# A change to a kernel

A Trainium2 kernel in Tile. Each change is traced through the code before it is run; then its result is given, and at the end why.

## The inputs

From the reference program:

~~~python
kernel_name = 'mk_cond_resid_d2_seqx_r2_223f79'
~~~

The reference program's inputs, by name, type and shape:

~~~text
x: float32 [2, 2048, 512]
itok_B_0_2: int32 [2]
itok_B_0_63: int32 [2]
L0_cond_wi: float32 [5, 512, 2048]
L0_cond_wo: float32 [5, 2048, 512]
L0_cond_swi: float32 [2, 512, 2048]
L0_cond_swo: float32 [2, 2048, 512]
L0_cond_g1: float32 [1536, 512]
L0_cond_g2: float32 [512, 3]
L1_cond_W: float32 [64, 512, 512]
L1_cond_b: float32 [64, 512]
~~~

## The kernel

This version passes the check below. Lines that stand in the diff are not repeated here, as marked.

~~~python
from contextlib import ExitStack
import concourse.bass as bass
import concourse.tile as tile
from concourse import mybir
from concourse.masks import make_identity
from concourse._compat import with_exitstack
F32 = mybir.dt.float32
AF = mybir.ActivationFunctionType
ALU = mybir.AluOpType
AX = mybir.AxisListType
PSUM = bass.MemoryType.PSUM
DRAM = bass.MemoryType.DRAM
P = 128
TB = 1024
TQ = 256
NP = 7
ADD, SUB = ALU.add, ALU.subtract
SLOT_A = {1: 0, 2: 2, 4: 3, 3: 4, 5: 5, 6: 6, 7: 7}
SLOT_B = {1: 0, 2: 2, 3: 3, 4: 4, 5: 5, 6: 6, 7: 7}
@with_exitstack
def cond_resid_kernel(
    ctx: ExitStack,
    tc: tile.TileContext,
    x: bass.AP,
    type_label: bass.AP,
    cat_ids: bass.AP,
    wi: bass.AP,
    wo: bass.AP,
    swi: bass.AP,
    swo: bass.AP,
    g1: bass.AP,
    g2: bass.AP,
    W: bass.AP,
    bvec: bass.AP,
    out: bass.AP,
):
    nc = tc.nc
    B, S, D = x.shape
    E, _, F = wi.shape
    NCAT = W.shape[0]
    NX = g2.shape[1]
    DC = D // P
    NG = F // P // 4
    NBB = S // TB
    NB = B * NBB
# ... lines 46 to 57 stand in the diff
    dram = ctx.enter_context(tc.tile_pool(name="dram", bufs=1, space=DRAM))
    ids = const.tile([1, 2, B], type_label.dtype, name="ids")
    nc.sync.dma_start(out=ids[:, 0, :], in_=type_label.rearrange("(o b) -> o b", o=1))
    nc.sync.dma_start(out=ids[:, 1, :], in_=cat_ids.rearrange("(o b) -> o b", o=1))
    label = [
        nc.sync.value_load(ids[0:1, 0, b : b + 1], min_val=0, max_val=E - 1)
        for b in range(B)
    ]
    cat = [
        nc.sync.value_load(ids[0:1, 1, b : b + 1], min_val=0, max_val=NCAT - 1)
        for b in range(B)
    ]
    ident = const.tile([P, P], F32, name="ident")
    make_identity(nc, ident)
    ones = const.tile([P, P], F32, name="ones")
    nc.vector.memset(ones, 1.0)
    g2_sb = const.tile([P, DC, NX], F32, name="g2_sb")
    nc.sync.dma_start(out=g2_sb, in_=g2.rearrange("(c p) n -> p c n", p=P))
    wi_v = wi.rearrange("e (c p) (r f) -> p (e c) r f", p=P, r=4)
    swi_v = swi.rearrange("e (c p) (r f) -> p (e c) r f", p=P, r=4)
    wo_v = wo.rearrange("e (r g p) d -> p (e r) g d", p=P, g=NG)
    swo_v = swo.rearrange("e (r g p) d -> p (e r) g d", p=P, g=NG)
    W_v = W.rearrange("e (c p) d -> p (e c) d", p=P)
    g1_v = g1.rearrange("(k p) d -> p k d", p=P)
    NE = 2 + B
# ... lines 83 to 97 stand in the diff
        (j, blk): dram.tile([P, DC, TB], F32, name=f"ys_{j}_{blk}")
# ... lines 99 to 331 stand in the diff
            6: ("acc", 21, 11),
            2: ("acc", 11, 11),
            5: ("store", 22, None),
            7: ("acc", 21, 21),
# ... lines 336 to 371 stand in the diff
                    )
                p = bank[bk, d]
                wt = w_tiles[n, 0, i, k]
                for g in range(2):
# ... lines 376 to 425 stand in the diff
            1: ("store", 21, None),
            2: ("acc", 11, 21),
            3: ("store", 12, None),
            7: ("store", 22, None),
            6: ("acc", 21, 21),
            5: ("store", 22, None),
# ... lines 432 to 489 stand in the diff
            for g in range(NG):
                nc.tensor.matmul(
                    p,
                    lhsT=wt[:, g, :],
                    rhs=op[:, g, :],
                    start=first and g == 0,
                    stop=True,
# ... lines 497 to 555 stand in the diff
            nc.vector.tensor_copy(gin[blk // NBB][:, slot_y, :], yf[:, :, 0])
        nc.sync.dma_start(out=ys[slot_y, blk], in_=yf)
    gin = [const.tile([P, NX, DC], F32, name=f"gin_{b}") for b in range(B)]
    gates = {}
    def gate(b):
        g1t = {}
        def fetch(k):
            g1t[k] = iop.tile([P, D], F32, tag="xn", name=f"g1_{b}_{k}")
            nc.sync.dma_start(out=g1t[k], in_=g1_v[:, k, :])
        fetch(0)
        fetch(1)
        yield
        yield
        pg = ps.tile([1, D], F32, tag="m", name=f"pg_{b}")
        n = NX * DC
        for k in range(n):
            nc.tensor.matmul(
                pg,
                lhsT=gin[b][:, k // DC, k % DC : k % DC + 1],
                rhs=g1t[k],
                start=(k == 0),
                stop=(k == n - 1),
            )
            if k + 2 < n:
                fetch(k + 2)
            yield
        hid = small.tile([1, D], F32, tag="hid", name=f"hid_{b}")
        nc.scalar.activation(hid, pg, AF.Relu)
        yield
        yield
        ph = ps.tile([P, DC], F32, tag="m", name=f"ph_{b}")
        for c in range(DC):
            nc.tensor.matmul(
                ph[:, c : c + 1],
                lhsT=hid[0:1, c * P : (c + 1) * P],
                rhs=ones[0:1, 0:1],
                start=(c == 0),
                stop=True,
                skip_group_check=True,
            )
        yield
        hT = small.tile([P, DC], F32, tag="hT", name=f"hT_{b}")
        nc.vector.tensor_copy(hT, ph)
        rbc = snp.tile([P, DC, P], F32, tag="sn", name=f"rbc_{b}")
        for c in range(DC):
            nc.vector.tensor_scalar(rbc[:, c, :], ones, hT[:, c : c + 1], None, ALU.mult)
        yield
        yield
        pl = ps.tile([P, NX], F32, tag="m", name=f"pl_{b}")
        for c in range(DC):
            nc.tensor.matmul(
                pl, lhsT=rbc[:, c, :], rhs=g2_sb[:, c, :], start=(c == 0), stop=(c == DC - 1)
            )
        yield
        logit = small.tile([P, NX], F32, tag="logit", name=f"logit_{b}")
        nc.vector.tensor_copy(logit, pl)
        mx = small.tile([P, 1], F32, tag="mx", name=f"mx_{b}")
        nc.vector.tensor_reduce(mx, logit, AX.X, ALU.max)
        nc.vector.tensor_scalar(logit, logit, mx, None, ALU.subtract)
        ex = small.tile([P, NX], F32, tag="ex", name=f"ex_{b}")
        nc.scalar.activation(ex, logit, AF.Exp)
        yield
        sm = small.tile([P, 1], F32, tag="sm", name=f"sm_{b}")
        nc.vector.tensor_reduce(sm, ex, AX.X, ALU.add)
        rs = small.tile([P, 1], F32, tag="rs", name=f"rs_{b}")
        nc.vector.reciprocal(rs, sm)
        g = small.tile([P, NX], F32, tag="g", name=f"g_{b}", bufs=2)
        nc.vector.tensor_scalar(g, ex, rs, None, ALU.mult)
        gates[b] = g
# ... lines 625 to 631 stand in the diff
        for _ in range(lag):
            yield
        for c in range(DC):
            v = w1[:, c, c * P : (c + 1) * P]
            nc.vector.tensor_tensor(v, v, ident, ADD)
        pb = ps.tile([P, D], F32, tag="m", name=f"pb_{blk}")
        nc.tensor.matmul(pb, lhsT=ones[0:1, :], rhs=brow, start=True, stop=True)
        bias = small.tile([P, D], F32, tag="bias", name=f"bias_{blk}")
        nc.vector.tensor_copy(bias, pb)
        yield
# ... lines 642 to 648 stand in the diff
                in_=xr[blk].rearrange("p (c q) t -> p c q t", c=DC)[:, :, q, h * P : (h + 1) * P],
            )
            for j in range(NX):
                nc.sync.dma_start(
                    out=m[:, j, :, :], in_=ys[j, blk][:, :, t * P : (t + 1) * P]
                )
            mixed[t] = m
        def mix(t):
            m = mixed[t]
            for j in range(NX):
                nc.vector.scalar_tensor_tensor(
                    m[:, 3, :, :], m[:, j, :, :], gates[b][:, j : j + 1], m[:, 3, :, :],
                    ALU.mult, ADD,
                )
                yield
        def mm(t):
            po[t] = ps.tile([P, D], F32, tag="m", name=f"po_{blk}_{t}")
            for c in range(DC):
                nc.tensor.matmul(
                    po[t], lhsT=mixed[t][:, 3, c, :], rhs=w1[:, c, :],
                    start=(c == 0), stop=(c == DC - 1),
                )
        def put(t):
# ... lines 672 to 678 stand in the diff
            yield
        for t in range(NT):
            yield from mix(t)
            yield
            mm(t)
            yield
            if t + 2 < NT:
# ... lines 686 to 743 stand in the diff
]
def kernel(**inputs):
    import numpy as _np
    import concourse.bacc as _bacc
    import concourse.tile as _tile
    from concourse.bass_utils import run_bass_kernel_spmd as _run
    nc = _bacc.Bacc("TRN2", target_bir_lowering=False, num_devices=1)
    arrays, args = {}, []
    for name in _INS:
        a = _np.ascontiguousarray(inputs[name])
        arrays[f"in_{name}_dram"] = a
        args.append(
            nc.dram_tensor(
                f"in_{name}_dram", a.shape, mybir.dt.from_np(a.dtype), kind="ExternalInput"
            ).ap()
        )
    out = nc.dram_tensor("out_0_dram", inputs['x'].shape, F32, kind="ExternalOutput").ap()
    with _tile.TileContext(nc) as tc:
        cond_resid_kernel(tc, *args, out)
    r = _run(nc, [arrays], core_ids=[0])
    return r.results[0]["out_0_dram"]
~~~

## The check

Each version is built for the chip and then run in the instruction-level simulator with its race detector on. The run must end, and the outputs must be finite and agree with the reference within bounds. A version can fail by a data race, a semaphore race, a deadlock, NaN or inf, wrong values, a read of memory that it has not written, or a refusal by the build. The simulator fills memory that was never written with NaN and refuses most reads of bytes that still belong to an earlier tile. Tile gives a tile its slot at its first write; tiles of one tag take their slots in the order in which the code first writes them, while other ready work may be reordered; a deadlock over slots is found when the kernel is built. The race detector takes semaphore waits and drains, with what follows from them, as order. Queue order serves between TensorE's matmuls and transposes, except in the row-tile case below; on another engine it does not order a compute instruction's write after an earlier compute instruction's read, whatever the distance. It also counts as data races, when nothing orders them, two engines on one PSUM bank and 32-partition quadrant, reads included; two matmuls from different row tiles of one tiling mode into one bank and quadrant; and two Pool instructions in which different Q7 cores both read or both write the same 16 partitions, the cores being counted from each operand's start partition. A wait on an engine's compute instruction covers its earlier compute instructions. Most reads of SBUF or PSUM bytes last written under another tensor's name are refused, padding included.

## Change 1, to the kernel above

~~~diff
--- before.py
+++ after.py
@@ -46,12 +46,12 @@
     assert DC == 4 and NG == 4
     const = ctx.enter_context(tc.tile_pool(name="const", bufs=1))
     qp = ctx.enter_context(tc.tile_pool(name="q", bufs=4))
-    xop = ctx.enter_context(tc.tile_pool(name="xo", bufs=2))
+    xp = ctx.enter_context(tc.tile_pool(name="xr", bufs=1))
     wp = ctx.enter_context(tc.tile_pool(name="w", bufs=12))
-    snp = ctx.enter_context(tc.tile_pool(name="sn", bufs=8))
+    snp = ctx.enter_context(tc.tile_pool(name="sn", bufs=6))
     topp = ctx.enter_context(tc.tile_pool(name="top", bufs=6))
     yp = ctx.enter_context(tc.tile_pool(name="y", bufs=1))
-    bigp = ctx.enter_context(tc.tile_pool(name="big", bufs=4))
+    bigp = ctx.enter_context(tc.tile_pool(name="big", bufs=1))
     iop = ctx.enter_context(tc.tile_pool(name="io", bufs=2))
     small = ctx.enter_context(tc.tile_pool(name="small", bufs=1))
     ps = ctx.enter_context(tc.tile_pool(name="ps", bufs=2, space=PSUM))
@@ -83,15 +83,10 @@
     units = [(e, blk) for e in range(2) for blk in range(NB)]
     units += [(2 + b, b * NBB + t) for b in range(B) for t in range(NBB)]
     ws = {
-        (e, kind, i): dram.tile([P, 8, 512], F32, name=f"ws_{e}_{kind}_{i}")
+        (e, kind, part): dram.tile([P, 16, 512], F32, name=f"ws_{e}_{kind}_{part}")
         for e in range(NE)
         for kind in range(2)
-        for i in range(1, 8)
-    }
-    xs = {
-        (blk, i): dram.tile([P, 8, TQ], F32, name=f"xs_{blk}_{i}")
-        for blk in range(NB)
-        for i in range(1, 8)
+        for part in "ost"
     }
     xr = {blk: dram.tile([P, 16, TQ], F32, name=f"xr_{blk}") for blk in range(NB)}
     ys = {
@@ -99,233 +94,262 @@
         for j in range(NX)
         for blk in range(NB)
     }
-    def blocks4(t, off=0):
-        return t[:, off : off + 2048].rearrange(
-            "p (a b c d f) -> p a b c d f", a=2, b=2, c=2, d=2
-        )
-    def small_bufs(tag):
-        return [(bigp.tile([P, 2048], F32, tag="big", name=f"{tag}_{n}"), 0) for n in range(4)]
-    def large_bufs(tag):
-        a = qp.tile([P, 4096], F32, tag="q", name=f"{tag}_qa")
-        b = qp.tile([P, 4096], F32, tag="q", name=f"{tag}_qb")
-        return [(a, 0), (a, 2048), (b, 0), (b, 2048)]
-    def sums(eng, kind, pick, put):
-        s = {}
-        for n in (3, 4, 5, 6, 7):
-            s[n] = put(n)
-        if kind == "a":
-            a11, a12, a21, a22 = pick(0, 0), pick(1, 0), pick(0, 1), pick(1, 1)
-            todo = [
-                (s[5], a21, a22, ADD),
-                (s[7], a11, a21, SUB),
-                (s[6], s[5], a11, SUB),
-                (s[3], a12, s[6], SUB),
-            ]
-        else:
-            b11, b12, b21, b22 = pick(0, 0), pick(0, 1), pick(1, 0), pick(1, 1)
-            todo = [
-                (s[5], b12, b11, SUB),
-                (s[7], b22, b12, SUB),
-                (s[6], b22, s[5], SUB),
-                (s[4], b21, s[6], SUB),
-            ]
-        for o, i0, i1, op in todo:
-            yield lambda o=o, i0=i0, i1=i1, op=op: eng.tensor_tensor(o, i0, i1, op)
-    def prep(eng, kind, bufs, load, store, dst, lo, lag):
-        slot = SLOT_A if kind == "a" else SLOT_B
-        n0 = 3 if kind == "a" else 4
-        place = lambda n: slot[n] - 4
-        (tr, orw), (tsm, os_), (to, oo), (tq, oq) = bufs()
-        raw = blocks4(tr, orw)
-        sm = tsm[:, os_ : os_ + 2048].rearrange("p (s b d f) -> p s b d f", s=4, b=2, d=2)
-        o_raw = to[:, oo : oo + 2048].rearrange("p (a c s f) -> p a c s f", a=2, c=2, s=4)
-        o_sum = tq[:, oq : oq + 2048].rearrange("p (n s f) -> p n s f", n=4, s=4)
-        yield from load(raw, tr, orw)
-        for f in sums(
-            eng,
-            kind,
-            lambda r, c: raw[:, r, :, c, :, :],
-            lambda n: sm[:, place(n), :, :, :] if 4 <= slot.get(n, 0) else None,
+    def sums_a(eng, pick, put):
+        a11, a12, a21, a22 = pick(0, 0), pick(1, 0), pick(0, 1), pick(1, 1)
+        for o, i0, i1, op in (
+            (put(5), a21, a22, ADD),
+            (put(7), a11, a21, SUB),
+            (put(6), put(5), a11, SUB),
+            (put(3), a12, put(6), SUB),
         ):
-            f()
-            yield
-        for f in sums(
-            eng,
-            kind,
-            lambda r, c: raw[:, :, r, :, c, :],
-            lambda n: o_raw[:, :, :, place(n), :] if 4 <= slot.get(n, 0) else None,
-        ):
-            f()
-            yield
-        for f in sums(
-            eng,
-            kind,
-            lambda r, c: sm[:, :, r, c, :],
-            lambda n: o_sum[:, :, place(n), :] if 4 <= slot.get(n, 0) else None,
-        ):
-            f()
-            yield
+            eng.tensor_tensor(o, i0, i1, op)
+            yield
+    def prep_w(e, kind, eng):
+        late = []
+        def tick():
+            for job in list(late):
+                job[0] -= 1
+                if job[0] <= 0:
+                    job[1]()
+                    late.remove(job)
+        def load(g):
+            t = bigp.tile([P, 2048], F32, tag="raw", bufs=1, name=f"pr_{e}_{kind}_{g}")
+            cols = slice(g * P, (g + 1) * P)
+            for c in range(DC):
+                if kind == 0 and e < 2:
+                    src = swi_v[:, e * DC + c, :, cols]
+                elif kind == 0:
+                    src = wi_v[:, bass.ds(label[e - 2] * DC + c, 1), :, cols]
+                    src = src.rearrange("p o r f -> p (o r) f")
+                elif e < 2:
+                    src = swo_v[:, e * 4 + c, g, :]
+                else:
+                    src = wo_v[:, bass.ds(label[e - 2] * 4 + c, 1), g, :]
+                    src = src.rearrange("p o d -> p (o d)")
+                dst = t[:, c * 512 : (c + 1) * 512]
+                if kind == 0:
+                    dst = dst.rearrange("p (r f) -> p r f", r=4)
+                nc.sync.dma_start(out=dst, in_=src)
+            return t
+        raws = {0: load(0)}
+        for _ in range(6):
+            yield
+        for g in range(NG):
+            new = lambda part: bigp.tile(
+                [P, 2048], F32, tag=part, bufs=1, name=f"p{part}_{e}_{kind}_{g}"
+            )
+            raw = raws[g].rearrange("p (a b c d f) -> p a b c d f", a=2, b=2, c=2, d=2)
+            ts, to, tt = new("s"), new("o"), new("t")
+            vs = ts.rearrange("p (s b d f) -> p s b d f", s=4, b=2, d=2)
+            vo = to.rearrange("p (a c s f) -> p a c s f", a=2, c=2, s=4)
+            vt = tt.rearrange("p (n s f) -> p n s f", n=4, s=4)
+            def store(part, t, g=g):
+                nc.sync.dma_start(
+                    out=ws[e, kind, part][:, :, g * P : (g + 1) * P],
+                    in_=t.rearrange("p (n f) -> p n f", n=16),
+                )
+            place = lambda n: SLOT_A[n] - 4
+            for _ in sums_a(eng, lambda r, c: raw[:, r, :, c, :, :], lambda n: vs[:, place(n)]):
+                tick()
+                yield
+            late.append([3, lambda t=ts: store("s", t)])
+            for _ in sums_a(
+                eng, lambda r, c: raw[:, :, r, :, c, :], lambda n: vo[:, :, :, place(n), :]
+            ):
+                tick()
+                yield
+            late.append([3, lambda t=to: store("o", t)])
+            if g + 1 < NG:
+                raws[g + 1] = load(g + 1)
+            for _ in sums_a(
+                eng, lambda r, c: vs[:, :, r, c, :], lambda n: vt[:, :, place(n), :]
+            ):
+                tick()
+                yield
+            late.append([3, lambda t=tt: store("t", t)])
+        while late:
+            tick()
+            yield
+    xraw = {}
+    def load_x(n, lag):
+        blk = units[n][1]
+        b, t0 = divmod(blk, NBB)
+        t = xraw[n] = xp.tile([P, 16, TQ], F32, tag="xr", name=f"x_{n}")
+        dst = t.rearrange("p (c q) f -> p c q f", c=DC)
+        xn = {}
+        def fetch(k):
+            r0 = t0 * TB + k * P
+            xn[k] = iop.tile([P, D], F32, tag="xn", name=f"xn_{blk}_{k}")
+            nc.sync.dma_start(out=xn[k], in_=x[b, r0 : r0 + P, :])
+        fetch(0)
+        fetch(1)
         for _ in range(lag):
             yield
-        for i in range(1, 8):
-            d = dst(i)
-            q = slot[i]
-            if q < 4:
-                a, c = divmod(q, 2)
-                for b in range(2):
-                    store(d[:, 2 * b : 2 * b + 2, lo : lo + P], raw[:, a, b, c, :, :])
-                store(d[:, 4:8, lo : lo + P], o_raw[:, a, c, :, :])
-            else:
-                store(
-                    d[:, 0:4, lo : lo + P],
-                    sm[:, q - 4, :, :, :].rearrange("p b d f -> p (b d) f"),
-                )
-                store(d[:, 4:8, lo : lo + P], o_sum[:, q - 4, :, :])
-            yield
-    def store_act(o, i):
-        nc.scalar.dma_start(out=o, in_=i)
-    def prep_w(e, kind, g, eng, bufs=small_bufs, lag=2):
-        cols = slice(g * P, (g + 1) * P)
-        def load(raw, t, off):
-            if kind == 0:
-                for c in range(DC):
-                    if e < 2:
-                        src = swi_v[:, e * DC + c, :, cols]
-                    else:
-                        src = wi_v[:, bass.ds(label[e - 2] * DC + c, 1), :, cols]
-                        src = src.rearrange("p o r f -> p (o r) f")
-                    nc.sync.dma_start(
-                        out=t[:, off + c * 512 : off + (c + 1) * 512].rearrange(
-                            "p (r f) -> p r f", r=4
-                        ),
-                        in_=src,
-                    )
-            else:
-                if e < 2:
-                    src = swo_v[:, e * 4 : e * 4 + 4, g, :]
-                else:
-                    src = wo_v[:, bass.ds(label[e - 2] * 4, 4), g, :]
-                nc.sync.dma_start(
-                    out=t[:, off : off + 2048].rearrange("p (r d) -> p r d", r=4), in_=src
-                )
-            for _ in range(lag):
+        for k in range(TB // P):
+            q, h = divmod(k, 2)
+            pt = ps.tile([P, DC, P], F32, tag="m", name=f"pt_{blk}_{k}")
+            for c in range(DC):
+                nc.tensor.transpose(pt[:, c, :], xn[k][:, c * P : (c + 1) * P], ident)
+            nc.scalar.activation(dst[:, :, q, h * P : (h + 1) * P], pt, AF.Copy)
+            if k + 2 < TB // P:
+                fetch(k + 2)
+            yield
+        nc.sync.dma_start(out=xr[blk], in_=t)
+    def reload_x(n):
+        t = xraw[n] = xp.tile([P, 16, TQ], F32, tag="xr", name=f"x_{n}")
+        nc.sync.dma_start(out=t, in_=xr[units[n][1]])
+    x_ops = {}
+    def x_sums(n, eng):
+        v = xraw[n].rearrange("p (a b c d) f -> p a b c d f", a=2, b=2, c=2)
+        raw = {(r, c): v[:, r, :, c, :, :] for r in range(2) for c in range(2)}
+        b11, b12, b21, b22 = raw[0, 0], raw[0, 1], raw[1, 0], raw[1, 1]
+        new = lambda k: topp.tile([P, 4, TQ], F32, tag="top", name=f"x{k}_{n}")
+        def outer(o, i0, i1):
+            for b in range(2):
+                eng.tensor_tensor(o[:, b], i0[:, b], i1[:, b], SUB)
                 yield
-        yield from prep(
-            eng,
-            "a",
-            lambda: bufs(f"pw_{e}_{kind}_{g}"),
-            load,
-            store_act,
-            lambda i: ws[e, kind, i],
-            g * P,
-            lag,
-        )
-    def prep_x(blk, h, eng, bufs=small_bufs, lag=2):
-        b, t0 = divmod(blk, NBB)
-        def load(raw, t, off):
-            xn, pt = {}, {}
-            def fetch(q):
-                r0 = t0 * TB + q * TQ + h * P
-                xn[q] = iop.tile([P, D], F32, tag="xn", name=f"xn_{blk}_{h}_{q}")
-                nc.sync.dma_start(out=xn[q], in_=x[b, r0 : r0 + P, :])
-            fetch(0)
-            fetch(1)
-            for _ in range(lag):
+        def inner(i, quad):
+            t = new(f"i{i}")
+            s = lambda k: t[:, SLOT_B[k] - 4, :]
+            pk = lambda r, c: quad[:, r, c, :]
+            for k, i0, i1 in (
+                (5, pk(0, 1), pk(0, 0)),
+                (6, pk(1, 1), s(5)),
+                (7, pk(1, 1), pk(0, 1)),
+                (4, pk(1, 0), s(6)),
+            ):
+                x_ops[n, i, k] = s(k)
+                eng.tensor_tensor(s(k), i0, i1, SUB)
                 yield
-            dst = t[:, off : off + 2048].rearrange("p (c q f) -> p c q f", c=4, q=4)
-            for q in range(4):
-                pt = ps.tile([P, DC, P], F32, tag="m", name=f"pt_{blk}_{h}_{q}")
-                for c in range(DC):
-                    nc.tensor.transpose(pt[:, c, :], xn[q][:, c * P : (c + 1) * P], ident)
-                nc.scalar.activation(dst[:, :, q, :], pt, AF.Copy)
-                if q + 2 < 4:
-                    fetch(q + 2)
-                yield
-            store_act(
-                xr[blk][:, :, h * P : (h + 1) * P],
-                t[:, off : off + 2048].rearrange("p (n f) -> p n f", f=P),
-            )
-        yield from prep(
-            eng,
-            "b",
-            lambda: bufs(f"px_{blk}_{h}"),
-            load,
-            store_act,
-            lambda i: xs[blk, i],
-            h * P,
-            lag,
-        )
+            for k, (r, c) in {1: (0, 0), 2: (1, 0), 3: (1, 1)}.items():
+                x_ops[n, i, k] = quad[:, r, c, :]
+        sq = lambda t: t.rearrange("p (b d) f -> p b d f", b=2)
+        yield from inner(1, b11)
+        t1, t2 = sq(new("t1")), sq(new("t2"))
+        yield from outer(t1, b12, b11)
+        yield from outer(t2, b22, t1)
+        yield from inner(6, t2)
+        yield "ready"
+        yield from inner(2, b21)
+        yield "next"
+        yield from inner(5, t1)
+        yield "next"
+        yield from outer(b12, b22, b12)
+        yield from inner(7, b12)
+        yield "next"
+        yield from outer(b21, b21, t2)
+        yield from inner(4, b21)
+        yield "next"
+        yield from inner(3, b22)
+        yield "next"
     SEQ_UP = [
-        ("x", 1, 0), ("x", 1, 1), ("z", 2, 0), ("x", 6, 0), ("x", 6, 1), ("z", 2, 1),
-        ("x", 7, 0), ("x", 7, 1), ("y", 5, 0), ("y", 5, 1), ("x", 4, 0), ("x", 4, 1),
+        ("x", 1, 0), ("x", 1, 1), ("y", 5, 0), ("y", 5, 1), ("x", 6, 0), ("x", 6, 1),
+        ("z", 2, 0), ("x", 7, 0), ("x", 7, 1), ("z", 2, 1), ("x", 4, 0), ("x", 4, 1),
         ("y", 3, 0), ("y", 3, 1),
     ]
-    K_UP = [1, 2, 6, 7, 5, 4, 3]
     I_UP = [1, 6, 2, 5, 7, 4, 3]
-    SEQ_DN = ["z2", "x6", "y5", "x7", "x1", "x4", "y3"]
-    K_DN = [1, 2, 6, 5, 7, 4, 3]
     I_DN = [1, 2, 3, 7, 6, 5, 4]
-    SNAP = {1: "a", 6: "b", 7: "c"}
+    SNAP = {6: "b", 7: "c"}
+    SLOTS_DN = [(1, name) for name in ("x1", "y5", "z2", "x6", "x7")]
+    for j, i in enumerate(I_DN):
+        if j:
+            SLOTS_DN += [(i, name) for name in ("z2", "x6", "y5", "x7")]
+        if j + 1 < NP:
+            SLOTS_DN.append((I_DN[j + 1], "x1"))
+        SLOTS_DN += [(i, "x4"), (i, "y3")]
+    K_UP = list(dict.fromkeys(k for _, k, _ in SEQ_UP))
     w_order = []
-    for n, (e, blk) in enumerate(units):
+    for n in range(len(units)):
         w_order += [(n, 0, i, k) for i in I_UP for k in K_UP]
-        dn = [(n, 1, i, k) for i in I_DN for k in K_DN]
-        for j in range(1, 7):
-            at = dn.index((n, 1, I_DN[j], 1))
-            dn.insert(at - 2, dn.pop(at))
-        w_order += dn
+        w_order += [(n, 1, i, int(name[1])) for i, name in SLOTS_DN]
     w_tiles, w_next = {}, [0]
     queued = set()
     def ready(name):
-        if name in queued:
-            finish({name})
+        while any(name == other for other, _ in prep_bg):
+            step(prep_bg)
         return name in queued
     def fetch_w(upto):
         while w_next[0] < min(upto, len(w_order)):
             n, kind, i, k = w_order[w_next[0]]
             e = units[n][0]
-            if not ready(f"w{e}{kind}"):
+            if not ready((e, kind)):
                 return
             t = wp.tile([P, NG, P], F32, tag="w", name=f"w_{n}_{kind}_{i}_{k}")
-            nc.sync.dma_start(
-                out=t.rearrange("p g f -> p (g f)"), in_=ws[e, kind, i][:, SLOT_A[k], :]
-            )
+            flat = t.rearrange("p g f -> p (g f)")
+            si, sk = SLOT_A[i], SLOT_A[k]
+            if si >= 4 and sk >= 4:
+                nc.sync.dma_start(out=flat, in_=ws[e, kind, "t"][:, (si - 4) * 4 + sk - 4, :])
+            elif si >= 4:
+                nc.sync.dma_start(out=flat, in_=ws[e, kind, "s"][:, (si - 4) * 4 + sk, :])
+            elif sk >= 4:
+                nc.sync.dma_start(out=flat, in_=ws[e, kind, "o"][:, si * 4 + sk - 4, :])
+            else:
+                (a, c), (b, d) = divmod(si, 2), divmod(sk, 2)
+                row, col = 2 * a + b, 2 * c + d
+                if kind == 0 and e < 2:
+                    nc.sync.dma_start(out=flat, in_=swi_v[:, e * DC + row, col, :])
+                elif kind == 0:
+                    src = wi_v[:, bass.ds(label[e - 2] * DC + row, 1), col, :]
+                    nc.sync.dma_start(out=flat, in_=src.rearrange("p o f -> p (o f)"))
+                elif e < 2:
+                    nc.sync.dma_start(
+                        out=t, in_=swo_v[:, e * 4 + row, :, col * P : (col + 1) * P]
+                    )
+                else:
+                    src = wo_v[:, bass.ds(label[e - 2] * 4 + row, 1), :, col * P : (col + 1) * P]
+                    nc.sync.dma_start(out=t, in_=src.rearrange("p o g f -> p (o g) f"))
             w_tiles[n, kind, i, k] = t
             w_next[0] += 1
     w_used = [0]
     def used_w():
         w_used[0] += 1
-        fetch_w(w_used[0] + 11)
-    x_tiles = {}
-    def fetch_x(n, i):
-        blk = units[n][1]
-        ready(f"x{blk}")
-        t = xop.tile([P, 8, TQ], F32, tag="xo", name=f"xo_{n}_{i}")
-        nc.sync.dma_start(out=t, in_=xs[blk, i])
-        x_tiles[n, i] = t
-    bg = []
-    def later(name, gen):
-        queued.add(name)
-        bg.append((name, gen))
-    def step(k=1):
-        for _ in range(k):
-            while bg:
-                try:
-                    next(bg[0][1])
-                    break
-                except StopIteration:
-                    bg.pop(0)
-    def finish(names):
-        while any(name in names for name, _ in bg):
-            step()
+        fetch_w(w_used[0] + 12)
+    prep_bg, other_bg = [], []
+    def step(bg):
+        while bg:
+            try:
+                next(bg[0][1])
+                return
+            except StopIteration:
+                bg.pop(0)
+    pace = {}
+    def paced(bg, rate):
+        c = pace[id(bg)] = pace.get(id(bg), 0.0) + rate
+        while c >= 1:
+            step(bg)
+            c -= 1
+        pace[id(bg)] = c
+    def advance(gen, count=None):
+        while count is None or count > 0:
+            mark = next(gen, "next")
+            if mark:
+                return True
+            if count is not None:
+                count -= 1
+        return False
+    INNER = {11: (0, 0), 12: (0, 1), 21: (1, 0), 22: (1, 1)}
     def qtile(n, name):
-        t = qp.tile([P, 4096], F32, tag="q", name=f"{name}_{n}")
-        return t
-    def blk_of(t, r, q):
+        return qp.tile([P, 4096], F32, tag="q", name=f"{name}_{n}")
+    def blk_of(t, cc):
+        r, q = INNER[cc]
         o = (r * 2 + q) * 1024
         return t[:, o : o + 1024].rearrange("p (g t) -> p g t", g=NG)
-    INNER = {11: (0, 0), 12: (0, 1), 21: (1, 0), 22: (1, 1)}
-    def up(n):
+    def make_tops(n, H, i, quad, tops):
+        b = lambda cc: blk_of(H[quad], cc)
+        def new(k):
+            t = tops[i, k] = topp.tile([P, NG, TQ], F32, tag="top", name=f"t_{n}_{i}_{k}")
+            return t
+        t1 = new(5)
+        nc.vector.tensor_tensor(t1, b(12), b(11), SUB)
+        yield
+        t2 = new(6)
+        nc.vector.tensor_tensor(t2, b(22), t1, SUB)
+        yield
+        nc.vector.tensor_tensor(new(7), b(22), b(12), SUB)
+        yield
+        nc.vector.tensor_tensor(new(4), b(21), t2, SUB)
+        yield
+    def up(n, xg, tops):
         O = {}
         plan = {
             1: ("store", 11, None),
@@ -336,36 +360,32 @@
             4: ("acc", 21, 21),
             3: ("acc", 12, 12),
         }
-        def half(q, cc, d):
-            return blk_of(O[q], *INNER[cc])[:, 2 * d : 2 * d + 2, :]
-        def relu(q):
-            for cc in (11, 21, 22, 12):
-                v = blk_of(O[q], *INNER[cc])
-                nc.scalar.activation(v, v, AF.Relu)
+        final = {2: 11, 4: 21, 3: 12}
         for j, i in enumerate(I_UP):
             mode, dst, src = plan[i]
+            store = mode == "store"
             if dst not in O:
                 O[dst] = qtile(n, f"h{dst}")
-            bank, sn = {}, {}
-            def take(cc, d, p, s=None):
-                if s is None:
-                    if mode == "store":
-                        nc.scalar.activation(half(dst, cc, d), p, AF.Copy)
-                    else:
-                        nc.vector.tensor_tensor(half(dst, cc, d), p, half(src, cc, d), ADD)
-                elif mode == "store":
-                    nc.vector.tensor_tensor(half(dst, cc, d), p, s, ADD)
-                else:
-                    nc.vector.tensor_tensor(s, p, s, ADD)
-                    nc.gpsimd.tensor_tensor(half(dst, cc, d), half(src, cc, d), s, ADD)
-            if j == 0 and n == 0:
-                fetch_x(n, i)
-            nxt = (n, I_UP[j + 1]) if j + 1 < NP else None
-            last_use = {}
-            for s, (_, k, _) in enumerate(SEQ_UP):
-                last_use[k] = s
+            if i == 7:
+                O[12] = qtile(n, "h12")
+            half = lambda q, cc, d: blk_of(O[q], cc)[:, 2 * d : 2 * d + 2, :]
+            bank, sn, seed = {}, {}, {}
+            def relu(q, cc):
+                v = blk_of(O[q], cc)
+                nc.scalar.activation(v, v, AF.Relu)
+            def wide(cc):
+                if i == 7:
+                    nc.vector.tensor_tensor(
+                        blk_of(O[12], cc), blk_of(O[21], cc), blk_of(O[22], cc), ADD
+                    )
+                elif i == 4:
+                    v = blk_of(O[22], cc)
+                    nc.vector.tensor_tensor(v, v, blk_of(O[21], cc), ADD)
+                    relu(22, cc)
+            done = False
+            tg = make_tops(n, O, 1, 11, tops) if i == I_UP[-1] else iter(())
             for s, (bk, k, d) in enumerate(SEQ_UP):
-                first = (bk, k) in (("x", 1), ("y", 5), ("z", 2))
+                first = (bk, k) in (("x", 1), ("y", 5))
                 if first:
                     bank[bk, d] = ps.tile(
                         [P, 2, TQ], F32, tag=bk, name=f"u{bk}_{n}_{i}_{d}"
@@ -376,50 +396,67 @@
                     nc.tensor.matmul(
                         p[:, g, :],
                         lhsT=wt[:, 2 * d + g, :],
-                        rhs=x_tiles[n, i][:, SLOT_B[k], :],
+                        rhs=x_ops[n, i, k],
                         start=first and g == 0,
                         stop=True,
                         skip_group_check=True,
                     )
-                if last_use[k] == s:
+                if all(kk != k for _, kk, _ in SEQ_UP[s + 1 :]):
                     used_w()
-                if s == 1 and nxt:
-                    fetch_x(*nxt)
-                if bk == "x" and k in SNAP:
+                if k == 1:
+                    z = bank["z", d] = ps.tile(
+                        [P, 2, TQ], F32, tag="z", name=f"uz_{n}_{i}_{d}"
+                    )
+                    if store:
+                        nc.scalar.activation(z, p, AF.Copy)
+                    else:
+                        nc.vector.tensor_tensor(z, p, half(src, 11, d), ADD)
+                elif bk == "x" and k in SNAP:
                     t = snp.tile([P, 2, TQ], F32, tag="sn", name=f"us_{n}_{i}_{k}_{d}")
-                    nc.scalar.activation(t, p, AF.Copy)
+                    if store:
+                        nc.scalar.activation(t, p, AF.Copy)
+                    else:
+                        nc.vector.tensor_tensor(
+                            t, p, half(src, 12 if k == 6 else 22, d), ADD
+                        )
                     sn[SNAP[k], d] = t
+                    if k == 7:
+                        nc.vector.tensor_tensor(
+                            half(dst, 22, d), bank["y", d], t, ADD
+                        )
+                        if d == 1 and i in final:
+                            relu(dst, 22)
                 elif bk == "z":
-                    take(11, d, p, sn["a", d])
-                elif k == 5:
-                    take(22, d, p, sn["c", d])
+                    nc.scalar.activation(
+                        half(dst, 11, d), p, AF.Relu if i in final else AF.Copy
+                    )
                 elif k == 4:
-                    take(21, d, p)
+                    if store:
+                        nc.scalar.activation(half(dst, 21, d), p, AF.Copy)
+                    else:
+                        nc.vector.tensor_tensor(
+                            half(dst, 21, d), p, half(src, 21, d), ADD
+                        )
+                    if d == 1 and i in final:
+                        relu(dst, 21)
                 elif k == 3:
-                    take(12, d, p, sn["b", d])
-                step(up_rate(n, s))
-            if i == 2:
-                relu(11)
-            elif i == 5:
-                O[12] = qtile(n, "h12")
-                for cc in (11, 22, 21, 12):
-                    nc.gpsimd.tensor_tensor(
-                        blk_of(O[12], *INNER[cc]),
-                        blk_of(O[21], *INNER[cc]),
-                        blk_of(O[22], *INNER[cc]),
-                        ADD,
-                    )
-            elif i == 7:
-                for cc in (11, 22, 21, 12):
-                    v = blk_of(O[22], *INNER[cc])
-                    nc.gpsimd.tensor_tensor(v, v, blk_of(O[21], *INNER[cc]), ADD)
-            elif i == 4:
-                relu(22)
-                relu(21)
-            elif i == 3:
-                relu(12)
+                    nc.vector.tensor_tensor(half(dst, 12, d), p, sn["b", d], ADD)
+                    if d == 1 and i in final:
+                        relu(dst, 12)
+                if s in (1, 3, 5, 8):
+                    wide({1: 11, 3: 22, 5: 21, 8: 12}[s])
+                if j < 5 and not done and s % 2 == 0:
+                    done = advance(xg, 1)
+                if s % 3 == 0:
+                    next(tg, None)
+                paced(prep_bg, RATE_UP.get(n, 0.26))
+                paced(other_bg, 0.5)
+            if j < 5 and not done:
+                advance(xg)
+            for _ in tg:
+                pass
         return O
-    def down(n, H):
+    def down(n, H, tops, prepare):
         e, blk = units[n]
         y = yp.tile([P, DC, 4, TQ], F32, tag="y", name=f"y_{n}")
         plan = {
@@ -432,58 +469,36 @@
             4: ("acc", 21, 21),
         }
         quad = {1: 11, 2: 21, 3: 22, 7: 12, 6: 22, 5: 11, 4: 21}
-        tops, bank, sn = {}, {}, {}
+        bank, sn = {}, {}
         def yb(q, cc):
             (m1, n1), (m2, n2) = INNER[q], INNER[cc]
             return y[:, 2 * m1 + m2, 2 * n1 + n2, :]
         def yq(q, m2):
             m1, n1 = INNER[q]
             return y[:, 2 * m1 + m2, 2 * n1 : 2 * n1 + 2, :]
-        def make_tops(i):
-            b = lambda cc: blk_of(H[quad[i]], *INNER[cc])
-            new = lambda k: topp.tile([P, NG, TQ], F32, tag="top", name=f"t_{n}_{i}_{k}")
-            t1 = tops[i, 5] = new(5)
-            nc.vector.tensor_tensor(t1, b(12), b(11), SUB)
-            yield
-            t2 = tops[i, 6] = new(6)
-            nc.vector.tensor_tensor(t2, b(22), t1, SUB)
-            yield
-            t3 = tops[i, 7] = new(7)
-            nc.vector.tensor_tensor(t3, b(22), b(12), SUB)
-            yield
-            t4 = tops[i, 4] = new(4)
-            nc.vector.tensor_tensor(t4, b(21), t2, SUB)
-            yield
-        def outer_sum(eng, o, i0, i1):
-            for cc in (11, 12, 22, 21):
-                bl = lambda q: blk_of(H[q], *INNER[cc])
-                eng.tensor_tensor(bl(o), bl(i0), bl(i1), SUB)
+        def outer_sum(o, i0, i1):
+            for cc in (11, 12, 21, 22):
+                bl = lambda q: blk_of(H[q], cc)
+                nc.vector.tensor_tensor(bl(o), bl(i0), bl(i1), SUB)
                 yield
+        def y_sums(*pairs):
+            for q, r in pairs:
+                for m2 in range(2):
+                    nc.vector.tensor_tensor(yq(q, m2), yq(q, m2), yq(r, m2), ADD)
         def chain(*gens):
             for g in gens:
                 yield from g
         def operand(i, k):
             if k in (1, 2, 3):
-                return blk_of(H[quad[i]], *INNER[{1: 11, 2: 21, 3: 22}[k]])
+                return blk_of(H[quad[i]], {1: 11, 2: 21, 3: 22}[k])
             return tops[i, k]
-        def take(i, cc, p, s=None):
+        def slot(i, name):
             mode, dst, src = plan[i]
-            if s is None:
-                if mode == "store":
-                    nc.scalar.activation(yb(dst, cc), p, AF.Copy)
-                else:
-                    nc.vector.tensor_tensor(yb(dst, cc), p, yb(src, cc), ADD)
-            elif mode == "store":
-                nc.vector.tensor_tensor(yb(dst, cc), p, s, ADD)
-            else:
-                nc.vector.tensor_tensor(s, p, s, ADD)
-                nc.vector.tensor_tensor(yb(dst, cc), yb(src, cc), s, ADD)
-        def slot(i, name):
+            store = mode == "store"
             bk, k = name[0], int(name[1])
-            first = name in ("x1", "y5", "z2")
+            first = name in ("x1", "y5")
             if first:
-                t = ps.tile([P, TQ], F32, tag=bk, name=f"d{bk}_{n}_{i}")
-                bank[i, bk] = t
+                bank[i, bk] = ps.tile([P, TQ], F32, tag=bk, name=f"d{bk}_{n}_{i}")
             p = bank[i, bk]
             wt = w_tiles[n, 1, i, k]
             op = operand(i, k)
@@ -497,59 +512,64 @@
                     skip_group_check=True,
                 )
             used_w()
-            if bk == "x" and k in SNAP:
-                t = snp.tile([P, TQ], F32, tag="sn", name=f"ds_{n}_{i}_{k}")
-                nc.scalar.activation(t, p, AF.Copy)
-                sn[i, SNAP[k]] = t
+            if k == 1:
+                z = bank[i, "z"] = ps.tile([P, TQ], F32, tag="z", name=f"dz_{n}_{i}")
+                if store:
+                    nc.scalar.activation(z, p, AF.Copy)
+                else:
+                    nc.vector.tensor_tensor(z, p, yb(src, 11), ADD)
+            elif bk == "x" and k in SNAP:
+                t = sn[i, SNAP[k]] = snp.tile(
+                    [P, TQ], F32, tag="sn", name=f"ds_{n}_{i}_{k}"
+                )
+                if store:
+                    nc.scalar.activation(t, p, AF.Copy)
+                else:
+                    nc.vector.tensor_tensor(t, p, yb(src, 12 if k == 6 else 22), ADD)
+                if k == 7:
+                    nc.vector.tensor_tensor(yb(dst, 22), bank[i, "y"], t, ADD)
             elif bk == "z":
-                take(i, 11, p, sn[i, "a"])
-            elif k == 5:
-                take(i, 22, p, sn[i, "c"]) if (i, "c") in sn else None
+                nc.scalar.activation(yb(dst, 11), p, AF.Copy)
             elif k == 4:
-                take(i, 21, p)
+                if store:
+                    nc.scalar.activation(yb(dst, 21), p, AF.Copy)
+                else:
+                    nc.vector.tensor_tensor(yb(dst, 21), p, yb(src, 21), ADD)
             elif k == 3:
-                take(i, 12, p, sn[i, "b"])
-            if name == "x7":
-                take(i, 22, bank[i, "y"], sn[i, "c"])
-        for _ in make_tops(1):
+                nc.vector.tensor_tensor(yb(dst, 12), p, sn[i, "b"], ADD)
+        tp = lambda i: make_tops(n, H, i, quad[i], tops)
+        jobs = {
+            1: lambda: chain(tp(2), outer_sum(11, 12, 11)),
+            2: lambda: chain(tp(3), outer_sum(12, 22, 12)),
+            3: lambda: chain(tp(7), outer_sum(22, 22, 11)),
+            7: lambda: chain(tp(6), outer_sum(21, 21, 22)),
+            6: lambda: tp(5),
+            5: lambda: tp(4),
+            4: lambda: iter(()),
+        }
+        at = {}
+        for j, i in enumerate(I_DN):
+            own = [s for s, (ii, name) in enumerate(SLOTS_DN) if ii == i and name != "x1"]
+            at[min(own)] = i
+        job = iter(())
+        for s, (i, name) in enumerate(SLOTS_DN):
+            if s in at:
+                for _ in job:
+                    pass
+                job = jobs[at[s]]()
+                if at[s] == 5:
+                    y_sums((12, 21), (21, 22))
+                elif at[s] == 4:
+                    y_sums((12, 22), (22, 21))
+            slot(i, name)
+            next(job, None)
+            if name in ("z2", "y5") and i != 1:
+                next(job, None)
+            prepare(s)
+            paced(prep_bg, RATE_DN.get(n, 0.25))
+            paced(other_bg, 1)
+        for _ in job:
             pass
-        dve_jobs = {
-            0: lambda: chain(make_tops(2)),
-            1: lambda: chain(make_tops(3)),
-            2: lambda: chain(outer_sum(nc.vector, 12, 22, 12), make_tops(7)),
-            3: lambda: chain(outer_sum(nc.vector, 22, 22, 11), make_tops(6)),
-            4: lambda: chain(make_tops(5)),
-            5: lambda: chain(make_tops(4)),
-        }
-        slot(1, "x1")
-        for j, i in enumerate(I_DN):
-            jobs = dve_jobs[j]() if j in dve_jobs else iter(())
-            if j == 1:
-                for _ in outer_sum(nc.gpsimd, 11, 12, 11):
-                    pass
-            if j == 4:
-                for _ in outer_sum(nc.gpsimd, 21, 21, 22):
-                    pass
-            for name in SEQ_DN:
-                if name == "x1":
-                    if j + 1 < NP:
-                        slot(I_DN[j + 1], name)
-                else:
-                    slot(i, name)
-                next(jobs, None)
-                if j in (2, 3):
-                    next(jobs, None)
-                step(down_rate(n, name))
-            for _ in jobs:
-                pass
-            if i == 6:
-                for m2 in range(2):
-                    nc.vector.tensor_tensor(yq(12, m2), yq(12, m2), yq(21, m2), ADD)
-                    nc.vector.tensor_tensor(yq(21, m2), yq(21, m2), yq(22, m2), ADD)
-            elif i == 5:
-                for m2 in range(2):
-                    nc.vector.tensor_tensor(yq(12, m2), yq(12, m2), yq(22, m2), ADD)
-                    nc.vector.tensor_tensor(yq(22, m2), yq(22, m2), yq(21, m2), ADD)
         slot_y = 0 if e >= 2 else e + 1
         yf = y.rearrange("p c q t -> p c (q t)")
         if blk % NBB == 0:
@@ -625,7 +645,7 @@
         yield
     def layer1(blk, lag):
         b, t0 = divmod(blk, NBB)
-        w1 = bigp.tile([P, DC, D], F32, tag="big", name=f"w1_{blk}")
+        w1 = bigp.tile([P, DC, D], F32, tag="s", bufs=1, name=f"w1_{blk}")
         nc.sync.dma_start(out=w1, in_=W_v[:, bass.ds(cat[b] * DC, DC), :])
         brow = small.tile([1, D], F32, tag="brow", name=f"brow_{blk}")
         nc.sync.dma_start(out=brow, in_=bvec[bass.ds(cat[b], 1), :])
@@ -642,7 +662,7 @@
         NT = TB // P
         mixed, po = {}, {}
         def fetch(t):
-            m = bigp.tile([P, 4, DC, P], F32, tag="big", name=f"mix_{blk}_{t}")
+            m = bigp.tile([P, 4, DC, P], F32, tag=("raw", "o", "t")[t % 3], bufs=1, name=f"mix_{blk}_{t}")
             q, h = divmod(t, 2)
             nc.sync.dma_start(
                 out=m[:, 3, :, :],
@@ -672,7 +692,7 @@
             o = iop.tile([P, D], F32, tag="o", name=f"o_{blk}_{t}")
             nc.vector.tensor_tensor(o, po[t], bias, ADD)
             r0 = t0 * TB + t * P
-            nc.scalar.dma_start(out=out[b, r0 : r0 + P, :], in_=o)
+            nc.sync.dma_start(out=out[b, r0 : r0 + P, :], in_=o)
         fetch(0)
         fetch(1)
         for _ in range(lag):
@@ -686,58 +706,59 @@
                 fetch(t + 2)
             put(t)
             yield
-    def up_rate(n, s):
-        return RATE_UP.get(n, 1 if s % 2 else 0)
-    def down_rate(n, name):
-        return RATE_DN.get(n, 1)
-    RATE_UP = {0: 1, 11: 1}
-    RATE_DN = {0: 1}
-    def run_now(gen):
-        for _ in gen:
-            pass
-    def together(*gens):
-        gens = list(gens)
+    RATE_UP = {0: 0.6}
+    RATE_DN = {}
+    with tc.manual_schedule():
+        zero = small.tile([1, 512], F32, tag="brow", name="zero")
+        nc.vector.memset(zero, 0.0)
+        for k in range(2):
+            pz = ps.tile([P, 512], F32, tag="z", name=f"prime_{k}")
+            nc.tensor.matmul(pz, lhsT=ones[0:1, :], rhs=zero, start=True, stop=True)
+        gens = [prep_w(0, 0, nc.vector), load_x(0, 0)]
         while gens:
             for g in list(gens):
-                try:
-                    next(g)
-                except StopIteration:
+                if next(g, "end") == "end":
                     gens.remove(g)
-    with tc.manual_schedule():
-        together(
-            prep_x(0, 0, nc.vector, large_bufs, 0),
-            prep_w(0, 0, 0, nc.gpsimd, small_bufs, 0),
-            prep_w(0, 0, 1, nc.gpsimd, large_bufs, 0),
-        )
-        together(
-            prep_x(0, 1, nc.vector, large_bufs, 0),
-            prep_w(0, 0, 2, nc.gpsimd, large_bufs, 0),
-            prep_w(0, 0, 3, nc.vector, small_bufs, 0),
-        )
-        queued.update({"w00", "x0"})
-        for g in range(4):
-            later("w01", prep_w(0, 1, g, nc.vector))
-        fetch_w(11)
+        queued.add((0, 0))
+        xg = x_sums(0, nc.gpsimd)
+        advance(xg)
+        fetch_w(12)
+        parts = [(e, kind) for e in range(NE) for kind in range(2)][1:]
         for n, (e, blk) in enumerate(units):
-            if n < 3:
-                for h in range(2):
-                    later(f"x{n + 1}", prep_x(n + 1, h, nc.gpsimd))
-            new = {1: 1, 4: 2, 8: 3}.get(n)
-            if new:
-                for kind in range(2):
-                    for g in range(4):
-                        later(f"w{new}{kind}", prep_w(new, kind, g, nc.gpsimd))
-            if n > 0:
-                fetch_x(n, I_UP[0])
-            H = up(n)
-            down(n, H)
+            if n < len(parts):
+                prep_bg.append((parts[n], prep_w(*parts[n], nc.gpsimd)))
+                queued.add(parts[n])
+            tops = {}
+            H = up(n, xg, tops)
+            coming = {}
+            def prepare(s, n=n):
+                m = n + 1
+                if m == len(units):
+                    return
+                if s == 0:
+                    if m < NB:
+                        coming["x"] = load_x(m, 2)
+                    else:
+                        reload_x(m)
+                next(coming.get("x", iter(())), None)
+                if s == 32:
+                    for _ in coming.get("x", ()):
+                        pass
+                    coming["s"] = x_sums(m, nc.gpsimd)
+                if s >= 32 and "r" not in coming and advance(coming["s"], 1):
+                    coming["r"] = True
+            down(n, H, tops, prepare)
+            if n + 1 < len(units):
+                xg = coming["s"]
+                if "r" not in coming:
+                    advance(xg)
             if e >= 2:
                 b = e - 2
                 if blk % NBB == 0:
-                    later(f"g{b}", gate(b))
-                later(f"l{blk}", layer1(blk, 2))
-        while bg:
-            step()
+                    other_bg.append((f"g{b}", gate(b)))
+                other_bg.append((f"l{blk}", layer1(blk, 3)))
+        while other_bg:
+            step(other_bg)
 _INS = [
     'x', 'itok_B_0_2', 'itok_B_0_63', 'L0_cond_wi', 'L0_cond_wo', 'L0_cond_swi',
     'L0_cond_swo', 'L0_cond_g1', 'L0_cond_g2', 'L1_cond_W', 'L1_cond_b',
~~~

### Trace

1. The hunks, in order.
- Pools: `xo` becomes `xr` (bufs 1), `sn` 8→6, `big` 4→1.
- `ws` is keyed by part o/s/t; `xs` is removed; new `sums_a`, `prep_w` (tags raw, s, o, t, deferred stores through `late`), `load_x`, `x_sums` (tag top, in-place sums on `xraw`), slot orders, `fetch_w` 12 ahead, pacing, `make_tops` moved out.
- `up`: bank z is seeded by ScalarE/VectorE and accumulated without `start`; `wide` replaces the Pool sums.
- `down`: the same z seeding, `SLOTS_DN`, `jobs`, `y_sums`.
- `layer1`: `w1` on tag s, `mix` on raw/o/t, output DMA on sync.
- Driver: two priming matmuls on tag z, new background lists.

2. Which part and tile does a deferred store write? The code is `late.append([3, lambda t=ts: store("s", t)])`. The lambda binds `t` but looks up `store` when it runs. `def store(part, t, g=g)` is redefined on every trip of `for g in range(NG)`, so a late call uses the newest `store` and its `g`. `tick()` runs once after each of the four instructions of a `sums_a` group.
- s job: appended after group s, count 3, fires on the third tick of group o, same trip. Correct `g`.
- o job: fires on the third tick of group t, same trip. Correct `g`.
- t job: appended at the end of trip g. The next ticks belong to group s of trip g+1, after `store` has been redefined.

3. The t job by hand, destination `ws[e, kind, part][:, :, g * P : (g + 1) * P]`.
- Trip 0's `tt` fires in trip 1 and lands in columns 128:256.
- Trip 1's `tt` fires in trip 2, columns 256:384.
- Trip 2's `tt` fires in trip 3, columns 384:512.
- Trip 3's `tt` fires in `while late: tick()`, with `store` still that of g=3, columns 384:512 again.

Columns 0:128 of every `ws[e, kind, "t"]` get no write. The two writes to 384:512 go to one DRAM tile, and Tile tracks write-after-write on it, so they are ordered. The slot of tag t is not a problem: the store is issued in group s of the next trip, before the next `tt` is first written in group t.

4. Who reads those columns, and when? `if si >= 4 and sk >= 4: nc.sync.dma_start(out=flat, in_=ws[e, kind, "t"][:, (si - 4) * 4 + sk - 4, :])` reads all 512 columns. `K_UP` is [1, 5, 6, 2, 7, 4, 3]. `w_order` entries 0–6 have i=1, `SLOT_A[1]=0`, and read part o or the raw weights. Entry 7 is (6,1): si=6, sk=0, part s. Entry 8 is (6,5): si=6, sk=5, part t, row 9. It is inside the first `fetch_w(12)`, so the DMA copies 128 never-written columns into `wt[:, 0, :]` of `w_0_0_6_5`. The simulator fills such memory with NaN.

5. Following the NaN. At j=1 (i=6), s=2, ("y",5,0), `lhsT=wt[:, 2 * d + g, :]` with d=0, g=0 is that block, so by values alone `p[:, 0, :]` of bank y would be NaN. At k=7, `tensor_tensor(half(dst, 22, d), bank["y", d], t, ADD)` would carry it into `O[21]`. In `down`, entries such as (7,5) read part t of kind 1 with the same hole at g=0; the matmuls would sum over g into `p`, then into `y`, `ys`, `mixed` and `out`, with no Relu after that point. Blocks 1 and 2 hold the sums of the wrong g as well. The output is therefore not right, even if the kernel builds.

6. Does the build have space? Per partition: q 4×16 = 64 KiB; xr 16; w 12×2 = 24; sn 6×2 = 12; top 6×4 = 24; y 16; big raw/s/o/t 4×8 = 32; io xn and o, 2×2 each = 8; small about 6 (brow, hid, bias at 2 each, plus slivers); const about 1.2. The total is about 203.5 KiB against about 208 KiB. In bytes the whole pools give 200,704 and small's three large tags 6,144; ident and ones add 1,024; about a dozen slivers at 32 to 128 bytes stay under 2,000. That gives at most 209,900 against about 212,800, which fits. PSUM tags m, x, y, z at 2 bufs each take 8 banks.

7. Does tag top deadlock with 6 slots? Unit 0 writes i1, t1, t2, i6, then i2 during j=0 and i5 during j=1, six in all. i7 at j=2 takes i1's slot, whose readers ended at j=0. i4 at j=3 needs a slot: i6 was last read at j=1, so one is free. i3 at j=4: i2 and t1's inner sums are done. At j=6 the four tops of i=1 join t2 and i3, again six. In `down`, tp(2) runs during slots 1–6: 5 and 6 fill the two free slots, and 7 and 4 follow x7 and y5 of i=1. `x_sums` of the next unit starts at s=32, one instruction a slot: i1 at 32, t1 at 36, t2 at 38, i6 at 40. These compete with the tops of i=5 and i=4. i=5 owns slots 35–38, 40, 41, and tp(4) writes at 35, 36, 37, 37. At s=37 the live tiles are tops(5) 7 and 4, tops(4) 5, 6, 7, i1 and t1, which makes seven, before tops(4) 4.

8. Step 7's slot numbers are checked again. i=1 takes 0–4, x1 of i=2 is 5, then 6, 7. i=2 takes 8–14, i=3 15–21, i=7 22–28, i=6 29–35, i=5 36–42, i=4 43–48. So tp(5) runs at 29–31 and tp(4) at 36–38. At s=32 the live tiles are tops(6) 7 (read at 32) and 4 (read at 34), four tops(5), and then i1. i1 waits on Pool for x7 at slot 32, already issued. At 36–38: tops(5) four, i1, then tops(4) 5 takes the slot freed at 34. tops(4) 6 needs another, freed by x6 at 37, whose matmuls need no later VectorE work. t1, tops(4) 7, 4 and t2 take slots freed at 38, 39 and 41, leaving one short until 44. Tops(4) 4, written fourth, waits on the VectorE queue for x4 at 41. Slot 41 accumulates in bank x after the x7 snapshot of slot 39, which for i=5 (store) is a ScalarE copy. Bank y was opened at 38, and x1 at 40 needs a bank x released earlier. No cycle is shown, though the margin is thin.

9. Seeded z banks. The priming matmuls use `start=True` over 128×512, so all bits of both z banks are set, and no later z matmul has `start`. The Trainium skill, PSUM — Partial Sum Buffer, says engine writes leave the bits alone and a matmul without the first flag adds where they are set. The seed is kept. Each VectorE operation takes one PSUM input, and the remaining Pool operations touch SBUF only.

10. Other reads. `reload_x` reads `xr[blk]`, written by `load_x` for every m < NB. `O[12]` is written by `wide` at i=7 before i=3 reads it. `layer1` shares tags with `prep_w`, which has ended by unit 8.

11. Weighing. The misplaced t store is certain on every schedule and is met in the first `fetch_w`. The hole is DRAM never written, which fills with NaN rather than holding an earlier tile's bytes, so the fault should show as NaN; a report as an unwritten read is the second possibility, and a slot deadlock on tag top a distant third. Forecast: NaN.

Verdict before the run: it produces NaN or inf (chance of passing: 2 in 100).

### Result

The version deadlocked.

~~~text
DeadlockException: Deadlock detected!
Tile ps_3_1_2_10511 (needed by I-10514, InstTensorTensor from kernel.py::105) is waiting for a slot of tag 's' of pool 'big' (bufs=1); all of that tag's slots are held by w1_0_10440.
Tile mix_0_0_10498 (needed by I-10499, InstDMACopy from kernel.py::667) is waiting for a slot of tag 'raw' of pool 'big' (bufs=1); all of that tag's slots are held by pr_3_1_2_10377.
If the tiles on a line above must be live at the same time, raise bufs= for their tag or give some of them another tag.
  line 782, in kernel: with _tile.TileContext(nc) as tc:
~~~

## Trying a fix

`ps_3_1_2` waits for tag s, held by `w1_0`; `mix_0_0` waits for raw, held by `pr_3_1_2`. `w1_0` stays live until layer 1 ends, layer 1 needs the mix tile, and `pr_3_1_2` stays live until the s and o sums. `layer1` was given the tags of `prep_w`, while `paced(prep_bg, ...)` leaves part (3, 1) at g=2 when `other_bg` reaches it, contrary to step 10. Draining `prep_bg` before queueing layer 1 needs no space. Two hidden faults are mended too: the late t store of step 3, and the doubled `next(job, None)` for i=3. For i=3 the doubled `next(job, None)` makes eight calls by slot 20, so `outer_sum(22, 22, 11)` overwrites block 22 before `y3` reads it at slot 21. One call a slot puts that write after it.

~~~diff
--- before.py
+++ after.py
@@ -167,5 +167,5 @@
                 tick()
                 yield
-            late.append([3, lambda t=tt: store("t", t)])
+            late.append([3, lambda t=tt, store=store: store("t", t)])
         while late:
             tick()
@@ -564,5 +564,5 @@
             slot(i, name)
             next(job, None)
-            if name in ("z2", "y5") and i != 1:
+            if name in ("z2", "y5") and i not in (1, 3):
                 next(job, None)
             prepare(s)
@@ -755,4 +755,6 @@
             if e >= 2:
                 b = e - 2
+                while prep_bg:
+                    step(prep_bg)
                 if blk % NBB == 0:
                     other_bg.append((f"g{b}", gate(b)))
~~~

All uses of raw, s, o and t by `prep_w` now precede layer 1, whose mix tiles rotate over three tags with each old tile read before its tag returns. The bound `store` fills all four column groups, and `y3` of i=3 reads the plain block. The drain adds no tile, and the slower i=3 job only delays writes of tag top and of `H[22]`. The remaining risk is the tight SBUF total or another fault that the build stop hid. Chance of passing: 84 in 100.

The patched version passed the check.

The run confirms that the three edits together pass the check (not run on a chip); it proves none alone. The drain cures the slot cycle and gives up spreading about 40 `prep_w` steps over unit 9. Pacing that ends part (3, 1) before `layer1` starts is another place to mend. "leaves part (3, 1) at g=2" is early: about 28 steps are done, so raw of g=2 is loaded, but its sums begin at step 31.

## Why change 1 failed

The deciding rule comes from the check and the message: a slot is given at first write, in code order per tag, and is free only after its holder's last use. The earlier kernel shared tag big too, but with four slots and one `bg` list that ran its generators one after another.

The second rule: an in-place write must be issued after the last matmul that reads the old block. Tile orders accesses as written. The earlier kernel changed `H[22]` at j=3, after i=3.

On a chip. The build stops while the instructions are being ordered, so no program exists and nothing reaches a chip.

The trace in hindsight. Step 10 went wrong: "`layer1` shares tags with `prep_w`, which has ended by unit 8." Each part yields 57 times, and `paced(prep_bg, ...)` supplies about 38 steps per unit, so the backlog grows until the last part is queued at unit 6. The six parts after (0, 1) need 342 steps; units 1 to 8 supply about 302. Part (3, 1) is therefore about 17 steps in when `layer1(0)` is queued, and about 11 more pass during `gate(0)`. `ready((e, kind))` forces that part only for unit 10. Steps 7 and 8 searched tag top and never traced raw, s, o and t.

Step 7 also had slips that did not decide the result. Its slot numbers for i=5 were off, as step 8 corrects. tp(2) runs in slots 1–4, not 1–6, and its third and fourth tiles follow y5 (slot 1) and x6 (slot 3) of i=1, not x7 and y5. t2 is not live at j=6, since its last reader, `outer(b21, b21, t2)`, is issued at j=3.

Step 11 called a slot deadlock "a distant third". A slot deadlock stops the build, so it comes before any NaN.

The late-bound `store` of steps 2 to 5 is real by the code, though its NaN never showed in a run. The trace did not count the calls of `next(job, None)` against `y3` of i=3, and so missed the wrong values there.

To carry over. When a change makes two separately paced generators share tags whose slots cannot hold the live tiles of both, count the steps of the first against its pacing rates, or find the line that drains it, before accepting that it ends before the second begins. Count in the same way where a paced job overwrites an operand in place. Rank a possible slot cycle ahead of any fault that needs a run.
